# A change to a kernel

A Trainium2 kernel in raw Bass. Each change is traced through the code before it is run; then its result is given, and at the end why.

## The inputs

The reference program's inputs, by name, type and shape:

~~~text
L0_attn_q: float32 [1, 2048, 128]
L0_attn_W_query: float32 [16, 128, 8]
L0_attn_W_key: float32 [16, 128, 8]
L0_attn_W_val: float32 [16, 128, 8]
L0_attn_W_out: float32 [16, 8, 128]
L0_ffn_slot_init: float32 [64, 128]
L0_ffn_slot_scale: float32 [64, 1]
L0_ffn_w1: float32 [64, 256]
L0_ffn_b1: float32 [64]
L0_ffn_w2: float32 [64, 64]
L0_ffn_b2: float32 [64]
L0_ffn_gru_wih: float32 [384, 128]
L0_ffn_gru_whh: float32 [384, 128]
L0_ffn_gru_bih: float32 [384]
L0_ffn_gru_bhh: float32 [384]
L0_ffn_wv: float32 [128, 128]
L0_ffn_bv: float32 [128]
L0_ffn_wo: float32 [128, 128]
L0_ffn_bo: float32 [128]
L0_ffn_tau: float32 [1]
L0_c: float32 [1, 128]
L0_wmod: float32 [128, 768]
L1_attn_Wq: float32 [128, 128]
L1_attn_Wk: float32 [128, 128]
L1_attn_Wv: float32 [128, 128]
L1_attn_Wb: float32 [128]
L1_attn_ln_g: float32 [128]
L1_attn_ln_b: float32 [128]
L1_ffn_gate_w: float32 [64, 128]
L1_ffn_gate_b: float32 [64]
L1_ffn_expert_w: float32 [64, 128, 128]
L1_ffn_expert_b: float32 [64, 128]
L1_c: float32 [1, 128]
L1_wmod: float32 [128, 768]
L2_attn_Wr: float32 [128, 128]
L2_attn_Wk: float32 [128, 128]
L2_attn_Wv: float32 [128, 128]
L2_attn_Wo: float32 [128, 128]
L2_attn_W1: float32 [512, 128]
L2_attn_b1: float32 [512]
L2_attn_W2: float32 [128, 512]
L2_attn_b2: float32 [128]
L2_attn_ln1_g: float32 [128]
L2_attn_ln1_b: float32 [128]
L2_attn_ln2_g: float32 [128]
L2_attn_ln2_b: float32 [128]
L2_ffn_CB: float32 [128, 128]
L2_ffn_SCB: float32 [128]
L2_ffn_bias: float32 [128]
L2_c: float32 [1, 128]
L2_wmod: float32 [128, 768]
L3_attn_wq: float32 [128, 128]
L3_attn_wk: float32 [128, 128]
L3_attn_wv: float32 [128, 128]
L3_attn_wgq: float32 [128, 64]
L3_attn_wgk: float32 [128, 64]
L3_attn_wgv: float32 [128, 64]
L3_attn_r_out_w: float32 [64, 128]
L3_attn_gate_local_w: float32 [16, 8]
L3_attn_gate_remote_w: float32 [16, 8]
L3_attn_w_out: float32 [128, 128]
L3_ffn_centroids: float32 [8, 128]
L3_ffn_ln_g: float32 [128]
L3_ffn_ln_b: float32 [128]
L3_ffn_w1: float32 [8, 128, 512]
L3_ffn_b1: float32 [8, 512]
L3_ffn_w2: float32 [8, 512, 128]
L3_ffn_b2: float32 [8, 128]
L3_c: float32 [1, 128]
L3_wmod: float32 [128, 768]
~~~

## The kernel

This version passes the check below. Parts that the changes do not touch are left out, as marked.

~~~python
from contextlib import ExitStack
from itertools import accumulate
import numpy as np
import concourse.bass as bass
from concourse import mybir
F32 = mybir.dt.float32
BF16 = mybir.dt.bfloat16
I32 = mybir.dt.int32
U32 = mybir.dt.uint32
ALU = mybir.AluOpType
ACT = mybir.ActivationFunctionType
AX_X = mybir.AxisListType.X
P = 128
S = 2048
NT = S // P
BANK = 512
NC4 = S // BANK
LN_EPS = 1e-5
SHIFT_A, SCALE_A, GATE_A, SHIFT_B, SCALE_B, GATE_B = range(6)
class Chain:
    def __init__(self, eng, sem):
        self.eng, self.sem, self.n = eng, sem, 0
# ... lines 23 to 27 left out
    def __call__(self, ins):
        self.mark(ins)
        self.wait()
class Stage:
    def __init__(self, nc, name):
        self.nc, self.name, self.ctx = nc, name, ExitStack()
# ... lines 34 to 38 left out
    def sb(self, name, shape, dt=F32):
        return self.ctx.enter_context(self.nc.sbuf_tensor(f"{self.name}_{name}", shape, dt))
    def ps(self, name, shape, dt=F32):
        return self.ctx.enter_context(self.nc.psum_tensor(f"{self.name}_{name}", shape, dt))
    def sem(self, name):
        return self.nc.alloc_semaphore(f"{self.name}_{name}")
# ... lines 45 to 56 left out
def bcast(ap, *shape):
    return ap.broadcast_to(list(shape))
def c4(j):
    return slice(j * BANK, (j + 1) * BANK)
def c1(t):
    return slice(t * P, (t + 1) * P)
# ... lines 63 to 69 left out
        ones = st.sb("ones", [P, P])
        ps = st.ps("ps", [P, 7, BANK])
# ... lines 72 to 83 left out
            def _(sp):
                sp.dma_start(c_cols[:], d["c_cols"]).then_inc(c_loaded, 16)
                for l in range(4):
                    sp.dma_start(wmod[:, l, :], d["wmod"][:, l, :]).then_inc(wmod_loaded[l], 16)
            @block.scalar
            def _(act):
                act.dma_start(g.x[:], d["x"].rearrange("(t p) f -> p t f", p=P)).then_inc(x_loaded, 16)
                act.dma_start(g.ident[:], d["ident"]).then_inc(x_loaded, 16)
                act.wait_ge(c_loaded, 16)
                act.activation(sig[:], c_cols[:], ACT.Sigmoid).then_inc(sig_done, 1)
                act.wait_ge(x_loaded, 32)
# ... lines 95 to 130 left out
    def __init__(self, st, layer):
        self.layer = layer
        self.floor = st.sb("gate_floor", [P, 2, P])
        self.sign = st.sb("gate_sign", [P, 2, P])
        self.step = st.sem("rows_finish")
    def __call__(self, pool, g):
        link = Chain(pool, self.step)
# ... lines 138 to 145 left out
def stage_norm(nc, g, name, src, normed, turned=None, scale_col=None, shift_col=None, beside=None):
# ... lines 147 to 153 left out
        ps = st.ps("ps", [P, 4, BANK])
# ... lines 155 to 161 left out
            def _(pool):
                if beside is not None:
                    beside(pool, g)
# ... lines 165 to 184 left out
            def _(pe):
                for t in range(NT if turned is not None else 0):
                    pe.wait_ge(tile_normed, t + 1)
                    mm = pe.transpose(ps[:, t // 4, c1(t % 4)], normed[:, t, :], g.ident[:])
                    if t % 4 == 3:
                        mm.then_inc(bank_full, 1)
            @block.scalar
            def _(act):
                act.wait_ge(var_ready, 1)
                act.activation(std[:], var[:], ACT.Sqrt).then_inc(std_ready, 1)
                for j in range(NC4 if turned is not None else 0):
                    act.wait_ge(bank_full, j + 1)
                    act.activation(turned[:, c4(j)], ps[:, j, :], ACT.Identity, bias=shift_col, scale=scale_col)
# ... lines 198 to 201 left out
def adaln(nc, g, layer, scale, shift, also=None):
    with Stage(nc, f"rows{layer}{scale}") as st:
# ... lines 204 to 210 left out
        stage_norm(nc, g, f"ada{layer}{scale}", g.x, g.xn, g.hT, mod_col(g, layer, scale), mod_col(g, layer, shift),
                   beside)
L0_H, L0_K = 16, 8
GROUP = 4
# ... lines 215 to 221 stand in the diff
MASK_BIG = -1e30
LOWEST = float(np.finfo(np.float32).min)
# ... lines 224 to 226 left out
def rest_parts(link, eng, parts, rest, full, done):
# ... lines 228 to 240 stand in the diff
        k = st.sb("k", [P, S])
        rest = st.sb("rest", [P, S])
        pool_rest = st.sb("pool_rest", [P, POOL_COLS.stop - POOL_COLS.start])
        ps = st.ps("ps", [P, 8, BANK])
# ... lines 245 to 247 left out
        v_filled = st.sem("v_filled")
# ... lines 249 to 264 stand in the diff
                        sp.wait_ge(pool_parts_done, 1)
                    for i in range(3):
                        sp.dma_start(dram[i], parts[i][:]).then_inc(stored, 16)
# ... lines 268 to 281 left out
            def _(act):
# ... lines 283 to 288 left out
                for j in range(NC4):
                    act.wait_ge(v_done, j + 1)
                    for t in range(4):
                        act.activation(V_aug[:, 4 * j + t, :, 0:L0_K],
                                       ps[:, j, c1(t)].rearrange("p (h k) -> p h k", h=L0_H), ACT.Identity)
# ... lines 294 to 300 stand in the diff
                    dve.wait_ge(parts_done, n + 1)
            @block.gpsimd
            def _(pool):
                pool.memset(V_aug[:, :, :, L0_K + 1:], 0.0).then_inc(v_filled, 1)
                pool.memset(V_aug[:, :, :, L0_K:L0_K + 1], 1.0).then_inc(v_filled, 1)
                pool.wait_ge(chunk_read, 2 * NC4)
                rest_parts(Chain(pool, pool_chain), pool, [p[:, POOL_COLS] for p in kp], pool_rest[:], k[:, POOL_COLS],
# ... lines 308 to 314 stand in the diff
        half_negmax = st.sb("half_negmax", [P, 2, NT, 2])
        negmax = st.sb("negmax", [P, NT])
        rest = st.sb("rest", [P, NT])
        nm = st.sb("nm", [P, 2, 3, NT], BF16)
        nm_rows = st.sb("nm_rows", [3 * NT, 2, P], BF16)
        pv_sb = st.sb("pv_sb", [P, 2, BANK])
        rden = st.sb("rden", [P, 4, NC4])
        ident16 = loads["ident16"]
        ps_m = st.ps("ps_m", [P, 2, 2 * BANK])
        ps_sv = st.ps("ps_sv", [P, 4, BANK])
        ps_s = ps_sv[:, 0:3, :]
        ps_v = ps_sv[:, 3, :]
# ... lines 327 to 330 left out
        loaded = [st.sem(f"loaded{b}") for b in range(HEAD_BUFS)]
        scored = [st.sem("scored_low"), st.sem("scored_high")]
        expd = st.sem("expd")
        pv_done = st.sem("pv_done")
        pv_copied = st.sem("pv_copied")
        m_filled = st.sem("m_filled")
        m_read = st.sem("m_read")
        nm_ready = st.sem("nm_ready")
        nm_placed = [st.sem("nm_placed0"), st.sem("nm_placed1")]
# ... lines 340 to 344 left out
        turns, place = [], {}
        negate_before = {}
        copy_before = {}
        plan = {}
# ... lines 349 to 376 left out
        with st.block() as block:
# ... lines 378 to 401 left out
            def _(pe):
# ... lines 403 to 430 left out
                def values(h, kt, part):
# ... lines 432 to 434 left out
                    for c in range(NC4):
                        if part == 0:
                            pe.wait_ge(expd, (h * NT + kt) * NC4 + c + 1)
# ... lines 438 to 444 left out
                for n in range(2 * NT):
                    t, half = n // 2, n % 2
                    if n >= 4:
                        pe.wait_ge(first_read, n - 3)
                    for i in range(2):
                        at = slice(HALF_ROWS * i, HALF_ROWS * i + TERMS)
                        pe.matmul(first_scores[n % 4][:, i * BANK:(i + 1) * BANK], Q[at, 0, c1(t)],
                                  K[at, 0, c4(2 * half + i)], start=True, stop=True).then_inc(first_filled, 1)
                pe.wait_ge(first_read, 2 * NT)
# ... lines 454 to 459 stand in the diff
                        todo = list(plan[h, kt])
                        for pair in range(2):
                            n = (h * NT + kt) * NC4 + 2 * pair
                            if n >= 2:
                                pe.wait_ge(expd, n - 1)
                            for i in range(2):
                                at = slice(HALF_ROWS * i, HALF_ROWS * i + WITH_MAX)
                                pe.matmul(ps_s[:, (n + i) % 3, :], K[at, h % HEAD_BUFS, c1(kt)],
                                          Q[at, h % HEAD_BUFS, c4(2 * pair + i)], start=True,
                                          stop=True).then_inc(scored[i], 1)
# ... lines 470 to 497 left out
                def copy_values(h):
                    dve.wait_ge(pv_done, NT * (h + 1))
                    if h >= 2:
                        dve.wait_ge(m_filled, filled_by[place["pv", h - 2]])
                    dve.tensor_copy(pv_sb[:, h % 2, :], ps_v).then_inc(pv_copied, 1)
# ... lines 503 to 529 left out
def stage_project_out(nc, loads, w_name, g, name, O, gate_row):
    with Stage(nc, name) as st:
        w = loads[w_name]
        OT = st.sb("OT", [P, S])
        ps_t = st.ps("ps_t", [P, 4, BANK])
# ... lines 535 to 539 left out
        with st.block() as block:
# ... lines 541 to 554 left out
            def _(act):
                for j in range(NC4):
                    act.wait_ge(turned, j + 1)
                    act.activation(OT[:, c4(j)], ps_t[:, j, :], ACT.Identity).then_inc(copied, 1)
# ... lines 559 to 566 left out
def layer0_attention(nc, d, g):
    with Stage(nc, "l0") as st:
        for_parts = Loads(nc, d, st, "parts", "l0_wqkv")
# ... lines 570 to 586 stand in the diff
    with Stage(nc, "l0route") as st:
# ... lines 588 to 603 left out
        ps_m = st.ps("ps_m", [P, BANK])
# ... lines 605 to 654 left out
            def _(pool):
                pool.memset(alphaT[SLOTS:SLOTS + 1, :], 1.0).then_inc(ones_row, 1)
                pool.wait_ge(ones_row, 1)
# ... lines 658 to 701 left out
        ones = st.sb("ones", [P, SLOTS])
# ... lines 703 to 715 left out
        ps_t = st.ps("ps_t", [P, BANK])
# ... lines 717 to 736 left out
            def _(sp):
                sp.wait_ge(loads.done, loads.all)
                sp.dma_start(out_w[SLOTS:SLOTS + 1, :], loads["l0_bo"][:]).then_inc(bo_placed, 16)
# ... lines 740 to 776 left out
            def _(act):
                act.wait_ge(gates_done, 1)
                act.activation(rz[:], ps_g[:, 0:256], ACT.Sigmoid).then_inc(rz_ready, 1)
                act.wait_ge(n_in, 1)
                act.activation(n[:], hn[:], ACT.Tanh).then_inc(n_ready, 1)
# ... lines 782 to 915 left out
        ps_t = st.ps("ps_t", [P, 2, BANK])
# ... lines 917 to 927 left out
        m_done = st.sem("m_done")
# ... lines 929 to 1060 left out
        ps_v = st.ps("ps_v", [P, 2, BANK])
        ps_s = st.ps("ps_s", [P, BANK])
# ... lines 1063 to 1088 left out
            def _(act):
                for c in range(NT):
                    act.wait_ge(o_done, c + 1)
                    act.activation(O[:, c, :], ps_o[:, c % 2, 0:P], ACT.Identity).then_inc(o_copied, 1)
# ... lines 1093 to 1116 left out
            def _(pool):
                pool.wait_ge(rows_ready, 1)
                pool.tensor_tensor(g.x[:], g.x[:], bcast(shift[:].unsqueeze(1), P, NT, P), ALU.add)\
                    .then_inc(shifted, 1)
                pool.wait_ge(shifted, 1)
# ... lines 1122 to 1138 left out
        O = st.sb("O", [P, NT, P])
# ... lines 1140 to 1158 left out
        ones = st.sb("ones", [P, P], BF16)
        ones_row = st.sb("ones_row", [P, EXPERTS])
        not_yet = loads["not_yet"]
# ... lines 1162 to 1169 left out
        place = st.sb("place", [P, EXPERTS, NT])
# ... lines 1171 to 1261 left out
        ps_t = st.ps("ps_t", [P, 2, BANK])
# ... lines 1263 to 1363 left out
def layer1_experts(nc, d, g):
    sorted_in = nc.dram_tensor("l1_sorted_in", [GANGS * GANG, P], F32, kind="Internal").ap()
    sorted_out = nc.dram_tensor("l1_sorted_out", [GANGS * GANG, P], F32, kind="Internal").ap()
    with Stage(nc, "l1ffn") as st:
        W = st.sb("W", [P, EXPERTS, P])
        zeros = st.sb("zeros", [P, P])
# ... lines 1370 to 1418 left out
    link = Chain(dve, m.step)
    link.mark(dve.memset(m.shifted[:], 0.0))
    link(dve.memset(m.count[:], 0.0))
    for _ in range(passes - 1):
# ... lines 1423 to 1429 left out
        link = Chain(dve, m.step)
# ... lines 1431 to 1444 left out
def stage_l2_mix(nc, loads, g, h_tm, r):
    with Stage(nc, "l2mix") as st:
        w = loads["l2_wrkvo"]
        X = st.sb("X", [P, 3, S])
# ... lines 1449 to 1453 left out
        ps = st.ps("ps", [P, 8, BANK])
# ... lines 1455 to 1476 left out
            def _(act):
                for n in range(3 * NC4):
                    act.wait_ge(in_done, n + 1)
                    act.activation(tokens_of(X_steps, LENGTH, n // NC4, n % NC4), by_chunk(ps[:, n % 8, :], LENGTH),
                                   ACT.Identity, scale=0.5).then_inc(in_copied, 1)
# ... lines 1482 to 1523 left out
        ps = st.ps("ps", [P, 8, BANK])
# ... lines 1525 to 1568 left out
        ps = st.ps("ps", [P, 4, BANK])
        ps_t = st.ps("ps_t", [P, 4, BANK])
# ... lines 1571 to 1592 left out
            def _(act):
                act.wait_ge(bias_ready, 1)
                act.wait_ge(h2_done, 1)
                for j in range(NC4):
                    act.activation(tokens_of(in_steps, OUT_LENGTH, 0, j), by_chunk(ps[:, j, :], OUT_LENGTH),
                                   ACT.Identity, scale=0.5, bias=half_b[:]).then_inc(h2_copied, 1)
# ... lines 1599 to 1619 left out
def layer2_spiking(nc, d, g):
    with Stage(nc, "l2") as st:
# ... lines 1622 to 1633 left out
        X = st.sb("X", [P, 4, S])
# ... lines 1635 to 1640 left out
        loads = Loads(nc, d, st, "product", "l2_CBT", "l2_SCB", "l2_bias")
# ... lines 1642 to 1646 left out
        ps = st.ps("ps", [P, 4, BANK])
# ... lines 1648 to 1653 left out
            def _(pe):
                pe.wait_ge(loads.done, loads.all)
                for t in range(NT):
                    mm = pe.matmul(ps[:, t // 4, c1(t % 4)], g.hT[:, c1(t)], w[:], start=True, stop=True)
                    if t % 4 == 3:
                        mm.then_inc(done, 1)
            @block.gpsimd
            def _(pool):
                pool.wait_ge(rows_ready, 1)
                pool.tensor_tensor(g.x[:], g.x[:], bcast(bias[:].unsqueeze(1), P, NT, P), ALU.add).then_inc(shifted, 1)
                pool.wait_ge(shifted, 1)
# ... lines 1665 to 1681 left out
WINDOW = 32
# ... lines 1683 to 1693 stand in the diff
# ... lines 1694 to 1699 left out
        ident16 = loads["ident16"]
# ... lines 1701 to 1706 left out
        probs = st.sb("probs", [P, PROBS, LAT_H, LATENTS])
        top = st.sb("top", [P, 2, LAT_H])
        den = st.sb("den", [P, 2, LAT_H])
        rden = st.sb("rden", [P, 2, LAT_H])
        PT = st.sb("PT", [P, 2, BANK])
        ps_a = st.ps("ps_a", [P, 4, BANK])
        ps_t = st.ps("ps_t", [P, 2, BANK])
# ... lines 1714 to 1724 left out
        scored = st.sem("scored")
        sub_ready = st.sem("sub_ready")
        expd = st.sem("expd")
# ... lines 1728 to 1734 left out
        with st.block() as block:
            @block.sync
            def _(sp):
                sp.wait_ge(stored, 16 * 6)
                for grp in range(2):
                    load_group(sp, Q, K, q_parts, k_parts, grp, group_loaded)
# ... lines 1741 to 1832 left out
            def _(dve):
# ... lines 1834 to 1845 left out
                for t in range(NT + 3):
                    if t < NT:
                        b = t % 2
                        dve.wait_ge(scored, t + 1)
                        s3 = ps_a[:, t % 4, :].rearrange("p (h n) -> p h n", h=LAT_H)
                        link(dve.tensor_reduce(top[:, b, :], s3, AX_X, ALU.max))
                        if t >= 2:
                            dve.wait_ge(expd, t - 1)
                        dve.tensor_tensor(sc[:, b], s3, bcast(top[:, b, :].unsqueeze(2), P, LAT_H, LATENTS),
                                          ALU.subtract).then_inc(sub_ready, 1)
                    if 1 <= t <= NT:
                        b, pb = (t - 1) % 2, (t - 1) % PROBS
                        dve.wait_ge(expd, t)
                        link(dve.tensor_reduce(den[:, b, :], probs[:, pb], AX_X, ALU.add))
                        if t >= 3:
                            dve.wait_ge(p_ready, t - 2)
                        dve.reciprocal(rden[:, b, :], den[:, b, :]).then_inc(rden_ready, 1)
# ... lines 1863 to 1878 stand in the diff
        nm_rows = st.sb("nm_rows", [3 * NT, GROUP, P], BF16)
# ... lines 1880 to 2072 stand in the diff
        remote_scaled = st.sem("remote_scaled")
        local_scaled = st.sem("local_scaled")
        heads = lambda ap: ap.rearrange("p t (h k) -> p (t h) k", k=L3_K)
        gate = lambda i: bcast(gates[:, i, :, :].rearrange("p t h -> p (t h)").unsqueeze(2), P, NT * L3_H, L3_K)
        with st.block() as block:
            @block.gpsimd
            def _(pool):
                pool.tensor_tensor(heads(gated[:]), heads(rem[:]), gate(1), ALU.mult)\
                    .then_inc(remote_scaled, 1)
                pool.wait_ge(remote_scaled, 1)
            @block.vector
            def _(dve):
                dve.tensor_tensor(heads(O[:]), heads(O[:]), gate(0), ALU.mult).then_inc(local_scaled, 1)
                dve.wait_ge(local_scaled, 1)
                dve.wait_ge(remote_scaled, 1)
                dve.tensor_tensor(O[:], O[:], gated[:], ALU.add)
def layer3_attention(nc, d, g):
    q_parts = nc.dram_tensor("l3_q_parts", [3, P, S], BF16, kind="Internal").ap()
    k_parts = nc.dram_tensor("l3_k_parts", [3, P, S], BF16, kind="Internal").ap()
# ... lines 2092 to 2116 stand in the diff
CAP = S // E3
# ... lines 2118 to 2120 left out
def stage_l3_select(nc, loads, nT, slot):
    with Stage(nc, "l3sel") as st:
        cent = loads["l3_centT"]
        multiples = loads["multiples"]
        before = loads["before"]
        not_yet = loads["not_yet"]
        ones = st.sb("ones", [P, P], BF16)
# ... lines 2128 to 2134 left out
        key = st.sb("key", [P, NT])
# ... lines 2136 to 2152 left out
        ps_s = st.ps("ps_s", [P, BANK])
        ps_c = st.ps("ps_c", [P, 2, BANK])
        ones_ready = st.sem("ones_ready")
        scored = st.sem("scored")
# ... lines 2157 to 2260 left out
        ones = st.sb("ones", [1, P])
# ... lines 2262 to 2266 left out
        ps_t = st.ps("ps_t", [P, 2, BANK])
# ... lines 2268 to 2386 left out
            def _(dve):
                affine(dve, dve_step, slice(0, SPLIT))
            @block.gpsimd
            def _(pool):
                affine(pool, pool_step, slice(SPLIT, NT))
def layer3_experts(nc, d, g):
    sorted_in = nc.dram_tensor("sorted_in", [S, P], F32, kind="Internal").ap()
    sorted_out = nc.dram_tensor("sorted_out", [S, P], F32, kind="Internal").ap()
# ... lines 2395 to 2410 left out
def program(nc, d, out, stages=None):
    with ExitStack() as ctx:
        g = Persistent()
        def sb(name, shape, dt=F32):
            return ctx.enter_context(nc.sbuf_tensor(name, shape, dt))
# ... lines 2416 to 2419 left out
        g.hT = sb("hT", [P, S])
        g.mod_rows = sb("mod_rows", [P, 4, 6, P])
        g.mod_cols = sb("mod_cols", [P, 24])
        g.ident = sb("ident_sb", [P, P])
        g.out = out
        stage_setup(nc, d, g)
        for layer_part in (stages or ALL_STAGES):
            with nc.cleanup_on_exit():
# ... lines 2428 to 2435 stand in the diff
    a = {k: np.asarray(v) for k, v in inp.items()}
    heads = lambda w: w.transpose(1, 0, 2).reshape(P, P)
    d = {
        "x": a["L0_attn_q"][0],
        "c_cols": np.concatenate([a[f"L{l}_c"] for l in range(4)], 0).T,
# ... lines 2441 to 2447 stand in the diff
    w1T = a["L0_ffn_w1"].T
    d.update({
        "l0_b1": a["L0_ffn_b1"][:, None], "l0_w1T": np.stack([w1T[:P], w1T[P:]], 1),
# ... lines 2451 to 2471 left out
    d.update({
# ... lines 2473 to 2476 left out
        "l2_ln1cols": np.stack([a["L2_attn_ln1_g"], a["L2_attn_ln1_b"]], 1),
        "l2_ln2g": rows(a["L2_attn_ln2_g"]), "l2_ln2b": rows(a["L2_attn_ln2_b"]),
# ... lines 2479 to 2487 stand in the diff
        "l3_wg": np.stack([a[f"L3_attn_wg{n}"] for n in "qkv"], 1),
        "l3_r_out": a["L3_attn_r_out_w"], "l3_wout": a["L3_attn_w_out"],
# ... lines 2490 to 2497 stand in the diff
        "l3_w2": a["L3_ffn_w2"].reshape(E3, 4, P, P).transpose(2, 0, 1, 3),
        "l3_b1": a["L3_ffn_b1"].reshape(E3, 4, P).transpose(2, 0, 1), "l3_b2": a["L3_ffn_b2"][None],
        "before": bits16(i < j),
# ... lines 2501 to 2518 left out
~~~

## The check

Each version is built for the chip and then run in the instruction-level simulator with its race detector on. The run must end, and the outputs must be finite and agree with the reference within bounds. A version can fail by a data race, a semaphore race, a deadlock, NaN or inf, wrong values, a read of memory that it has not written, or a refusal by the build. The simulator fills memory that was never written with NaN and refuses most reads of bytes that still belong to an earlier tile.

## Change 1, to the kernel above

~~~diff
--- before.py
+++ after.py
@@ -215,7 +215,6 @@
 SPLITS_Q = (0, 0, 1, 0, 1, 2)
 SPLITS_K = (0, 1, 0, 2, 1, 0)
 HEAD_BUFS = 3
-MAX_ROW = 64
 HALF_ROWS = 64
 TERMS = 6 * L0_K
 WITH_MAX = TERMS + 3
@@ -228,13 +227,7 @@
     link(eng.tensor_tensor(rest, full, parts[0], ALU.subtract))
     link(eng.tensor_copy(parts[1], rest))
     eng.tensor_tensor(parts[2], rest, parts[1], ALU.subtract).then_inc(done, 1)
-class ClearOperand:
-    def __init__(self, st, operand):
-        self.operand, self.cleared = operand, st.sem("operand_cleared")
-    def __call__(self, pool, g):
-        pool.memset(self.operand[:].bitcast(F32), 0.0).then_inc(self.cleared, 1)
-        pool.wait_ge(self.cleared, 1)
-def stage_project_parts(nc, loads, w_name, g, name, V_aug, q, qp, kp, K, ones_rows, ones_at, drams=(), stored=None):
+def stage_project_parts(nc, loads, w_name, g, name, V_aug, q, qp, kp, drams=(), stored=None):
     POOL_COLS = slice(1280, S)
     with Stage(nc, name) as st:
         w = loads[w_name]
@@ -249,16 +242,10 @@
         pool_parts_done = st.sem("pool_parts_done")
         pool_chain = st.sem("pool_chain")
         parts_done = st.sem("parts_done")
-        cleared = st.sem("cleared")
-        ones_placed = st.sem("ones_placed")
         chain = st.sem("chain")
         with st.block() as block:
             @block.sync
             def _(sp):
-                sp.wait_ge(cleared, 1)
-                for row in ones_at:
-                    sp.dma_start(K[row:row + 3], ones_rows).then_inc(ones_placed, 16)
-                sp.wait_ge(ones_placed, 16 * len(ones_at))
                 for n, (parts, dram) in enumerate(zip((qp, kp), drams)):
                     sp.wait_ge(parts_done, n + 1)
                     if n == 1:
@@ -294,7 +281,6 @@
             @block.vector
             def _(dve):
                 link = Chain(dve, chain)
-                dve.memset(K[:].bitcast(F32), 0.0).then_inc(cleared, 1)
                 for n, (parts, full, cols) in enumerate(((qp, q, slice(0, S)), (kp, k, slice(0, POOL_COLS.start)))):
                     dve.wait_ge(chunk_read, NC4 * (n + 1))
                     rest_parts(link, dve, [p[:, cols] for p in parts], rest[:, cols], full[:, cols], parts_done)
@@ -308,7 +294,7 @@
                            pool_parts_done)
                 pool.wait_ge(pool_parts_done, 1)
                 pool.wait_ge(v_filled, 2)
-def stage_l0_attend(nc, loads, g, V_aug, qp, kp, Q, K, O):
+def stage_l0_attend(nc, loads, g, V_aug, qp, kp, Q, K, ones_placed, O):
     LEAD = 4
     with Stage(nc, "l0att") as st:
         probs = st.sb("probs", [P, 2, NC4, BANK])
@@ -454,6 +440,7 @@
                 for kt in range(LEAD):
                     for what in plan[-1, kt]:
                         run(what)
+                pe.wait_ge(ones_placed, 2 * 16)
                 for h in range(L0_H):
                     pe.wait_ge(nm_placed[h % 2], 2 * 16 * (h // 2 + 1))
                     for kt in range(NT):
@@ -570,17 +557,20 @@
         for_attend = Loads(nc, d, st, "attend", "ident16")
         for_out = Loads(nc, d, st, "out", "l0_wout")
         Q = st.sb("Q", [P, HEAD_BUFS, S], BF16)
+        K = st.sb("K", [P, HEAD_BUFS, S], BF16)
+        ones_placed = st.sem("ones_placed")
+        for half in range(2):
+            at = HALF_ROWS * half + TERMS
+            nc.sync.dma_start(K[at:at + 3], d["ones_l0"]).then_inc(ones_placed, 16)
         adaln(nc, g, 0, SCALE_A, SHIFT_A)
         O = st.sb("O", [P, NT, P])
         V_aug = st.sb("V_aug", [P, NT, L0_H, 32])
-        K = st.sb("K", [P, HEAD_BUFS, S], BF16)
         qp = [st.sb(f"qp{i}", [P, S], BF16) for i in range(3)]
         kp = [st.sb(f"kp{i}", [P, S], BF16) for i in range(3)]
         with Stage(nc, "l0q") as st_q:
             q = st_q.sb("q", [P, S])
-            stage_project_parts(nc, for_parts, "l0_wqkv", g, "l0proj", V_aug, q, qp, kp, K,
-                                d["ones_l0"], (TERMS, HALF_ROWS + TERMS))
-        stage_l0_attend(nc, for_attend, g, V_aug, qp, kp, Q, K, O)
+            stage_project_parts(nc, for_parts, "l0_wqkv", g, "l0proj", V_aug, q, qp, kp)
+        stage_l0_attend(nc, for_attend, g, V_aug, qp, kp, Q, K, ones_placed, O)
         stage_project_out(nc, for_out, "l0_wout", g, "l0out", O, mod_row(g, 0, GATE_A))
 SLOTS, TOPK, HID = 64, 8, 64
 def stage_l0_route(nc, loads, g, alpha, alphaT, w):
@@ -1683,11 +1673,26 @@
 SPAN = P + WINDOW
 L3_H, L3_K = 16, 8
 LAT_H, LAT_K, LATENTS = 8, 8, 64
+GROUP_BUFS = 3
+BLOCKS = 8
+MASK_ROWS = 2 * WINDOW + BLOCKS
+L3_TERMS = MASK_ROWS + 6 * L3_K
+L3_WITH_MAX = L3_TERMS + 3
 def load_group(sp, Q, K, q_parts, k_parts, grp, loaded):
     for r in range(6):
         for operand, dram, part, at in ((Q, q_parts, SPLITS_Q[r], 0), (K, k_parts, SPLITS_K[r], WINDOW)):
             src = dram[part, GROUP * L3_K * grp:GROUP * L3_K * (grp + 1), :].rearrange("(h k) t -> k h t", k=L3_K)
-            sp.dma_start(operand[L3_K * r:L3_K * (r + 1), grp % 2, :, at:at + S], src).then_inc(loaded[grp % 2], 16)
+            row = MASK_ROWS + L3_K * r
+            sp.dma_start(operand[grp % GROUP_BUFS][row:row + L3_K, :, at:at + S], src)\
+              .then_inc(loaded[grp % GROUP_BUFS], 16)
+CONSTANT_ROWS = 16 * 5
+def load_constant_rows(sp, d, Q, K, buf, placed):
+    for operand, name in ((Q, "local_mask_q"), (K, "local_mask_k")):
+        sp.dma_start(operand[buf][0:MASK_ROWS], bcast(d[name].unsqueeze(1), MASK_ROWS, GROUP, S + WINDOW))\
+          .then_inc(placed, 16)
+    sp.dma_start(K[buf][L3_TERMS:L3_WITH_MAX], d["ones_l3"]).then_inc(placed, 16)
+    sp.dma_start(K[buf][MASK_ROWS:L3_TERMS, :, 0:WINDOW], d["zeros_l3"][0:L3_TERMS - MASK_ROWS]).then_inc(placed, 16)
+    sp.dma_start(Q[buf][MASK_ROWS:L3_WITH_MAX, :, S:S + WINDOW], d["zeros_l3"]).then_inc(placed, 16)
 def stage_l3_latent(nc, loads, g, q, rem, gates, Q, K, q_parts, k_parts, stored, group_loaded):
     PROBS = 3
     with Stage(nc, "l3lat") as st:
@@ -1863,16 +1868,11 @@
                     if t >= 3:
                         dve.wait_ge(rem_done, t - 2)
                         dve.tensor_copy(rem[:, t - 3, :], ps_r[:, (t - 3) % 2, 0:P]).then_inc(rem_copied, 1)
-def stage_l3_local(nc, loads, g, V_aug, Q, K, q_parts, k_parts, loaded, O):
+def stage_l3_local(nc, d, loads, g, V_aug, Q, K, q_parts, k_parts, loaded, constants_placed, O):
     NG = L3_H // GROUP
-    FIRST, PACE = 6, 2
-    ahead = lambda t: range(PACE * (t - FIRST), PACE * (t - FIRST + 1)) if FIRST <= t < FIRST + NT // PACE else ()
-    NEGATE = FIRST + NT // PACE
+    TURN_BUFS, SCORE_BUFS = 3, 3
     with Stage(nc, "l3loc") as st:
-        mask_q = loads["mask_q"]
-        mask_k = loads["mask_k"]
         ident16 = loads["ident16"]
-        maxima = st.sb("maxima", [P, NT, GROUP])
         negmax = st.sb("negmax", [P, GROUP, NT])
         rest = st.sb("rest", [P, GROUP, NT])
         nm = st.sb("nm", [P, GROUP, 3, NT], BF16)
@@ -1880,193 +1880,183 @@
         probs = st.sb("probs", [P, 3, GROUP, SPAN])
         pv_sb = st.sb("pv_sb", [P, 2, BANK])
         rden = st.sb("rden", [P, 4, GROUP])
-        ps_m = st.ps("ps_m", [P, 2, BANK])
-        ps_s = st.ps("ps_s", [P, 4, BANK])
-        ps_v = st.ps("ps_v", [P, BANK])
-        ps_t = st.ps("ps_t", [P, BANK])
-        cleared = st.sem("cleared")
+        ps_m = st.ps("ps_m", [P, TURN_BUFS, BANK])
+        ps_s = st.ps("ps_s", [P, SCORE_BUFS, BANK])
+        ps_v = st.ps("ps_v", [P, 2, BANK])
         m_done = st.sem("m_done")
         m_read = st.sem("m_read")
         nm_ready = st.sem("nm_ready")
-        nm_turned = st.sem("nm_turned")
-        nm_rows_ready = st.sem("nm_rows_ready")
         nm_placed = st.sem("nm_placed")
         scored = st.sem("scored")
         expd = st.sem("expd")
         pv_done = st.sem("pv_done")
         pv_copied = st.sem("pv_copied")
-        pv_turned = st.sem("pv_turned")
-        o_ready = st.sem("o_ready")
         chain = st.sem("chain")
         heads2 = lambda ap: ap.rearrange("p (h c) -> p h c", h=2)
+        maxima_at = {(0, t): [(1, 10 + t)] for t in range(6)}
+        maxima_at.update({(0, 8 + t): [(2, t)] for t in range(8)})
+        maxima_at.update({(1, t): [(2, 8 + t)] for t in range(8)})
+        maxima_at.update({(2, 2 + t): [(3, 2 * t), (3, 2 * t + 1)] for t in range(8)})
+        nm_at = {(0, 7): 1, (1, 9): 2, (2, 11): 3}
+        turns, place, plan, before = [], {}, {}, {}
+        def add(what):
+            place[what] = len(turns)
+            turns.append(what)
+        def add_maxima(grp, t):
+            for half in range(2):
+                add(("max", grp, t, half))
+            if t == NT - 1:
+                before.setdefault(len(turns), []).append(("negate", grp))
+        for t in range(NT):
+            add_maxima(0, t)
+        for t in range(10):
+            add_maxima(1, t)
+            if t == 1:
+                add(("nm", 0))
+        plan["lead"] = list(turns)
+        for grp in range(NG):
+            for t in range(NT):
+                at = len(turns)
+                n = NC4 * grp + (t - 5) // 4
+                if t % 4 == 1 and n >= 0:
+                    before.setdefault(len(turns), []).append(("copy", n))
+                if t % 4 == 2 and n >= 0 and t != 2 or t == 2 and grp >= 1:
+                    add(("pv", NC4 * grp + (t - 6) // 4))
+                for m in maxima_at.get((grp, t), ()):
+                    add_maxima(*m)
+                if (grp, t) in nm_at:
+                    add(("nm", nm_at[grp, t]))
+                plan[grp, t] = turns[at:]
+        before.setdefault(len(turns), []).append(("copy", NC4 * NG - 1))
+        add(("pv", NC4 * NG - 1))
         with st.block() as block:
             @block.sync
             def _(sp):
+                load_group(sp, Q, K, q_parts, k_parts, 2, loaded)
+                load_constant_rows(sp, d, Q, K, 2, constants_placed)
                 for grp in range(NG):
-                    if grp >= 2:
-                        sp.wait_ge(scored, (grp - 1) * NT)
-                        load_group(sp, Q, K, q_parts, k_parts, grp, loaded)
-                        sp.wait_ge(cleared, grp - 1)
-                    sp.wait_ge(nm_rows_ready, grp + 1)
+                    if grp == 2:
+                        sp.wait_ge(scored, 2 * NT)
+                        load_group(sp, Q, K, q_parts, k_parts, 3, loaded)
+                    sp.wait_ge(m_read, place["nm", grp] + 1)
                     for h in range(GROUP):
-                        sp.dma_start(Q[MAX_ROW:MAX_ROW + 3, grp % 2, h, 0:S], nm_rows[:, h, :]).then_inc(nm_placed, 16)
-            @block.gpsimd
-            def _(pool):
-                for grp in range(2, NG):
-                    pool.wait_ge(scored, (grp - 1) * NT)
-                    pool.memset(Q[MAX_ROW:MAX_ROW + 3, grp % 2, :, :], 0.0).then_inc(cleared, 1)
+                        sp.dma_start(Q[grp % GROUP_BUFS][L3_TERMS:L3_WITH_MAX, h, 0:S], nm_rows[:, h, :])\
+                          .then_inc(nm_placed, 16)
             @block.tensor
             def _(pe):
                 pe.wait_ge(loads.done, loads.all)
-                def maxima_of(grp, t):
-                    par = grp % 2
-                    if t == 0:
-                        pe.wait_ge(loaded[par], 16 * 12 * (grp // 2 + 1))
-                        if grp >= 2:
-                            pe.wait_ge(cleared, grp - 1)
-                    for half in range(2):
-                        n = 2 * (NT * grp + t) + half
-                        if n >= 2:
-                            pe.wait_ge(m_read, n - 1)
-                        dst = ps_m[:, n % 2, 0:2 * SPAN]
-                        pe.matmul(dst, ident16[:], bcast(mask_q[:, min(t, 1), :, :], P, 2, SPAN), start=True,
-                                  stop=False)
-                        for i in range(2):
-                            h = 2 * half + i
-                            mm = pe.matmul(dst[:, i * SPAN:(i + 1) * SPAN], Q[:, par, h, c1(t)],
-                                           K[:, par, h, t * P:t * P + SPAN], start=False, stop=(i == 1))
-                        mm.then_inc(m_done, 1)
-                def turn_maxima(grp):
-                    pe.wait_ge(nm_ready, grp + 1)
-                    if grp >= 1:
-                        pe.wait_ge(o_ready, NC4 * (grp - 1) + 3)
+                def run(what):
+                    i = place[what]
+                    if i >= TURN_BUFS:
+                        pe.wait_ge(m_read, i - TURN_BUFS + 1)
+                    dst = ps_m[:, i % TURN_BUFS, :]
+                    if what[0] == "max":
+                        _, grp, t, half = what
+                        if t == 0 and half == 0:
+                            pe.wait_ge(loaded[grp % GROUP_BUFS], 16 * 12 * (grp // GROUP_BUFS + 1))
+                            pe.wait_ge(constants_placed, CONSTANT_ROWS * min(max(grp + 1, 2), GROUP_BUFS))
+                        for k in range(2):
+                            h = 2 * half + k
+                            mm = pe.matmul(dst[:, k * SPAN:(k + 1) * SPAN], Q[grp % GROUP_BUFS][0:L3_TERMS, h, c1(t)],
+                                           K[grp % GROUP_BUFS][0:L3_TERMS, h, t * P:t * P + SPAN], start=True,
+                                           stop=True)
+                    elif what[0] == "nm":
+                        pe.wait_ge(nm_ready, what[1] + 1)
+                        for h in range(GROUP):
+                            mm = pe.transpose(dst[0:3 * NT, h * 64:h * 64 + 64].bitcast(BF16),
+                                              nm[:, h, :, :].rearrange("p s t -> p (s t)"), ident16[:])
+                    else:
+                        n = what[1]
+                        pe.wait_ge(pv_copied, n + 1)
+                        for k in range(4):
+                            mm = pe.transpose(dst[:, c1(k)], pv_sb[:, n % 2, c1(k)], g.ident[:])
+                    mm.then_inc(m_done, 1)
+                def values(n):
+                    grp, t = n // NT, n % NT
+                    pe.wait_ge(expd, 2 * (n + 1))
+                    if t % 4 == 0 and n >= 8:
+                        pe.wait_ge(pv_copied, n // 4 - 1)
                     for h in range(GROUP):
-                        mm = pe.transpose(ps_t[0:3 * NT, h * 64:h * 64 + 64].bitcast(BF16),
-                                          nm[:, h, :, :].rearrange("p s t -> p (s t)"), ident16[:])
-                    mm.then_inc(nm_turned, 1)
-                def values(grp, t):
-                    n = NT * grp + t
-                    pe.wait_ge(expd, n + 1)
-                    if t % 4 == 0 and n >= 4:
-                        pe.wait_ge(pv_copied, n // 4)
-                    for h in range(GROUP):
-                        out = ps_v[32 * h:32 * h + 32, c1(t % 4)]
+                        out = ps_v[32 * h:32 * h + 32, n // 4 % 2, c1(t % 4)]
                         mm = pe.matmul(out, V_aug[:, t, GROUP * grp + h, :], probs[:, n % 3, h, 0:P], start=True,
                                        stop=(t == 0), skip_group_check=True)
                     if t >= 1:
                         for h in range(GROUP):
-                            out = ps_v[32 * h:32 * h + 32, c1(t % 4)]
+                            out = ps_v[32 * h:32 * h + 32, n // 4 % 2, c1(t % 4)]
                             mm = pe.matmul(out[:, 0:WINDOW], V_aug[:, t - 1, GROUP * grp + h, :],
                                            probs[:, (n - 1) % 3, h, P:SPAN], start=False, stop=True,
                                            skip_group_check=True)
                     mm.then_inc(pv_done, 1)
-                def turn_values(n):
-                    pe.wait_ge(pv_copied, n + 1)
+                for what in plan["lead"]:
+                    run(what)
+                for n in range(NG * NT):
+                    grp, t = n // NT, n % NT
+                    if t == 0:
+                        pe.wait_ge(nm_placed, 16 * GROUP * (grp + 1))
+                    for half in range(2):
+                        u = 2 * n + half
+                        if u >= SCORE_BUFS:
+                            pe.wait_ge(expd, u - SCORE_BUFS + 1)
+                        for k in range(2):
+                            h = 2 * half + k
+                            mm = pe.matmul(ps_s[:, u % SCORE_BUFS, k * SPAN:(k + 1) * SPAN],
+                                           K[grp % GROUP_BUFS][0:L3_WITH_MAX, h, WINDOW + t * P:WINDOW + (t + 1) * P],
+                                           Q[grp % GROUP_BUFS][0:L3_WITH_MAX, h, t * P:t * P + SPAN], start=True,
+                                           stop=True)
+                        mm.then_inc(scored, 1)
+                    for what in plan[grp, t]:
+                        run(what)
                     if n >= 1:
-                        pe.wait_ge(o_ready, n)
-                    if n % NC4 == NC4 - 1 and n // NC4 + 1 < NG:
-                        pe.wait_ge(nm_rows_ready, n // NC4 + 2)
-                    elif n == 0:
-                        pe.wait_ge(nm_rows_ready, 1)
-                    for i in range(4):
-                        mm = pe.transpose(ps_t[:, c1(i)], pv_sb[:, n % 2, c1(i)], g.ident[:])
-                    mm.then_inc(pv_turned, 1)
-                for t in range(NT):
-                    maxima_of(0, t)
-                turn_maxima(0)
-                for grp in range(NG):
-                    pe.wait_ge(nm_placed, 16 * GROUP * (grp + 1))
-                    par = grp % 2
-                    for t in range(NT + 1):
-                        if grp + 1 < NG:
-                            for m in ahead(t)[:1]:
-                                maxima_of(grp + 1, m)
-                            if t == NT - 1:
-                                turn_maxima(grp + 1)
-                        if t < NT:
-                            n = NT * grp + t
-                            if n >= 2:
-                                pe.wait_ge(expd, n - 1)
-                            for half in range(2):
-                                dst = ps_s[:, 2 * (n % 2) + half, 0:2 * SPAN]
-                                pe.matmul(dst, ident16[:], bcast(mask_k[:], P, 2, SPAN), start=True, stop=False)
-                                for i in range(2):
-                                    h = 2 * half + i
-                                    mm = pe.matmul(dst[:, i * SPAN:(i + 1) * SPAN],
-                                                   K[:, par, h, WINDOW + t * P:WINDOW + (t + 1) * P],
-                                                   Q[:, par, h, t * P:t * P + SPAN], start=False, stop=(i == 1))
-                            mm.then_inc(scored, 1)
-                        if grp + 1 < NG:
-                            for m in ahead(t)[1:]:
-                                maxima_of(grp + 1, m)
-                        if t >= 1:
-                            values(grp, t - 1)
-                        if t >= 6 and (t - 6) % 4 == 0:
-                            turn_values(NC4 * grp + (t - 6) // 4)
-                    turn_values(NC4 * grp + NC4 - 1)
+                        values(n - 1)
+                values(NG * NT - 1)
+                run(("pv", NC4 * NG - 1))
             @block.scalar
             def _(act):
-                for n in range(NG * NT):
-                    act.wait_ge(scored, n + 1)
+                for u in range(2 * NG * NT):
+                    n, half = u // 2, u % 2
+                    act.wait_ge(scored, u + 1)
                     if n >= 3:
                         act.wait_ge(pv_done, n - 1)
-                    b = 2 * (n % 2)
-                    act.activation(probs[:, n % 3, :, :].rearrange("p (b h) c -> p b (h c)", b=2),
-                                   ps_s[:, b:b + 2, 0:2 * SPAN], ACT.Exp).then_inc(expd, 1)
+                    act.activation(probs[:, n % 3, 2 * half:2 * half + 2, :].rearrange("p h c -> p (h c)"),
+                                   ps_s[:, u % SCORE_BUFS, 0:2 * SPAN], ACT.Exp).then_inc(expd, 1)
             @block.vector
             def _(dve):
                 link = Chain(dve, chain)
-                def maxima_of(grp, t):
-                    for half in range(2):
-                        n = 2 * (NT * grp + t) + half
-                        dve.wait_ge(m_done, n + 1)
-                        dve.tensor_reduce(maxima[:, t, 2 * half:2 * half + 2], heads2(ps_m[:, n % 2, 0:2 * SPAN]),
-                                          AX_X, ALU.max).then_inc(m_read, 1)
                 def negate(grp):
-                    dve.wait_ge(m_read, 2 * NT * (grp + 1))
-                    link(dve.tensor_scalar(negmax[:], maxima[:].rearrange("p t h -> p h t"), -1.0, None, ALU.mult))
+                    dve.wait_ge(m_read, place["max", grp, NT - 1, 1] + 1)
                     if grp >= 1:
-                        dve.wait_ge(nm_turned, grp)
+                        dve.wait_ge(m_done, place["nm", grp - 1] + 1)
                     splits_of(link, dve, [nm[:, :, i, :] for i in range(3)], rest[:], negmax[:], nm_ready)
-                def copy_maxima(grp):
-                    dve.wait_ge(nm_turned, grp + 1)
-                    if grp >= 1:
-                        dve.wait_ge(nm_placed, 16 * GROUP * grp)
-                    dve.tensor_copy(nm_rows[:], ps_t[0:3 * NT, 0:4 * 64].bitcast(BF16).rearrange(
-                        "p (h q) -> p h q", h=GROUP)).then_inc(nm_rows_ready, 1)
                 def copy_values(n):
                     dve.wait_ge(pv_done, 4 * (n + 1))
                     if n >= 2:
-                        dve.wait_ge(pv_turned, n - 1)
-                    dve.tensor_copy(pv_sb[:, n % 2, :], ps_v[:]).then_inc(pv_copied, 1)
-                def values_of(n):
-                    grp, c = n // NC4, n % NC4
-                    dve.wait_ge(pv_turned, n + 1)
-                    v = ps_t[:, 0:BANK].rearrange("p (t h k) -> p t h k", t=4, h=GROUP)
-                    link(dve.reciprocal(rden[:], v[:, :, :, L3_K]))
-                    o = O[:, 4 * c:4 * c + 4, L3_K * GROUP * grp:L3_K * GROUP * (grp + 1)].rearrange(
-                        "p t (h k) -> p t h k", k=L3_K)
-                    dve.tensor_tensor(o, v[:, :, :, 0:L3_K], bcast(rden[:].unsqueeze(3), P, 4, GROUP, L3_K),
-                                      ALU.mult).then_inc(o_ready, 1)
-                for t in range(NT):
-                    maxima_of(0, t)
-                negate(0)
-                copy_maxima(0)
-                for grp in range(NG):
-                    for t in range(NT):
-                        if grp + 1 < NG:
-                            for m in ahead(t):
-                                maxima_of(grp + 1, m)
-                            if t == NEGATE:
-                                negate(grp + 1)
-                        if t >= 4 and t % 4 == 0:
-                            copy_values(NC4 * grp + t // 4 - 1)
-                        if t >= 6 and t % 4 == 2:
-                            values_of(NC4 * grp + t // 4 - 1)
-                    if grp + 1 < NG:
-                        copy_maxima(grp + 1)
-                    copy_values(NC4 * grp + NC4 - 1)
-                    values_of(NC4 * grp + NC4 - 1)
+                        dve.wait_ge(m_done, place["pv", n - 2] + 1)
+                    dve.tensor_copy(pv_sb[:, n % 2, :], ps_v[:, n % 2, :]).then_inc(pv_copied, 1)
+                for i, what in enumerate(turns):
+                    for action, number in before.get(i, ()):
+                        (negate if action == "negate" else copy_values)(number)
+                    if what[0] == "max" and what[2] == 0 and what[3] == 0 and what[1] >= 1:
+                        dve.wait_ge(nm_ready, what[1])
+                    dve.wait_ge(m_done, i + 1)
+                    src = ps_m[:, i % TURN_BUFS, :]
+                    if what[0] == "max":
+                        _, grp, t, half = what
+                        dve.tensor_reduce(negmax[:, 2 * half:2 * half + 2, t], heads2(src[:, 0:2 * SPAN]), AX_X,
+                                          ALU.max, negate=True).then_inc(m_read, 1)
+                    elif what[0] == "nm":
+                        grp = what[1]
+                        if grp >= 1:
+                            dve.wait_ge(nm_placed, 16 * GROUP * grp)
+                        dve.tensor_copy(nm_rows[:], src[0:3 * NT, 0:4 * 64].bitcast(BF16).rearrange(
+                            "p (h q) -> p h q", h=GROUP)).then_inc(m_read, 1)
+                    else:
+                        grp, c = what[1] // NC4, what[1] % NC4
+                        v = src[:, 0:BANK].rearrange("p (t h k) -> p t h k", t=4, h=GROUP)
+                        link(dve.reciprocal(rden[:], v[:, :, :, L3_K]))
+                        o = O[:, 4 * c:4 * c + 4, L3_K * GROUP * grp:L3_K * GROUP * (grp + 1)].rearrange(
+                            "p t (h k) -> p t h k", k=L3_K)
+                        dve.tensor_tensor(o, v[:, :, :, 0:L3_K], bcast(rden[:].unsqueeze(3), P, 4, GROUP, L3_K),
+                                          ALU.mult).then_inc(m_read, 1)
 def stage_l3_mix(nc, O, rem, gates):
     with Stage(nc, "l3mix") as st:
         gated = st.sb("gated", [P, NT, P])
@@ -2092,25 +2082,31 @@
     with Stage(nc, "l3") as st:
         for_parts = Loads(nc, d, st, "parts", "l3_wqkv")
         for_latent = Loads(nc, d, st, "latent", "l3_wg", "l3_r_out", "head_rows", "l3_gates", "lat_causal", "ident16")
-        for_local = Loads(nc, d, st, "local", "mask_q", "mask_k", "ident16")
+        for_local = Loads(nc, d, st, "local", "ident16")
         for_out = Loads(nc, d, st, "out", "l3_wout")
-        Q = st.sb("Q", [P, 2, GROUP, S + WINDOW], BF16)
-        adaln(nc, g, 3, SCALE_A, SHIFT_A, ClearOperand(st, Q))
+        Q = [st.sb(f"Q{b}", [P, GROUP, S + WINDOW], BF16) for b in range(2)]
+        K = [st.sb(f"K{b}", [P, GROUP, WINDOW + S], BF16) for b in range(2)]
+        constants_placed = st.sem("constants_placed")
+        for b in range(2):
+            load_constant_rows(nc.sync, d, Q, K, b, constants_placed)
+        adaln(nc, g, 3, SCALE_A, SHIFT_A)
         V_aug = st.sb("V_aug", [P, NT, L3_H, 32])
         rem = g.xn
         gates = st.sb("gates", [P, 2, NT, L3_H])
-        K = st.sb("K", [P, 2, GROUP, WINDOW + S], BF16)
-        loaded = [st.sem("loaded0"), st.sem("loaded1")]
+        loaded = [st.sem(f"loaded{b}") for b in range(GROUP_BUFS)]
         stored = st.sem("stored")
         with Stage(nc, "l3q") as st_q:
             q = st_q.sb("q", [P, S])
             qp = [st_q.sb(f"qp{i}", [P, S], BF16) for i in range(3)]
             kp = [st_q.sb(f"kp{i}", [P, S], BF16) for i in range(3)]
-            stage_project_parts(nc, for_parts, "l3_wqkv", g, "l3proj", V_aug, q, qp, kp, K,
-                                d["ones_l3"], (MAX_ROW,), (q_parts, k_parts), stored)
+            stage_project_parts(nc, for_parts, "l3_wqkv", g, "l3proj", V_aug, q, qp, kp,
+                                (q_parts, k_parts), stored)
             stage_l3_latent(nc, for_latent, g, q, rem, gates, Q, K, q_parts, k_parts, stored, loaded)
-        O = st.sb("O", [P, NT, P])
-        stage_l3_local(nc, for_local, g, V_aug, Q, K, q_parts, k_parts, loaded, O)
+        O = g.hT[:].rearrange("p (t f) -> p t f", t=NT)
+        with Stage(nc, "l3kq") as st_kq:
+            Q.append(st_kq.sb("Q2", [P, GROUP, S + WINDOW], BF16))
+            K.append(st_kq.sb("K2", [P, GROUP, WINDOW + S], BF16))
+            stage_l3_local(nc, d, for_local, g, V_aug, Q, K, q_parts, k_parts, loaded, constants_placed, O)
         stage_l3_mix(nc, O, rem, gates)
         stage_project_out(nc, for_out, "l3_wout", g, "l3out", O, mod_row(g, 3, GATE_A))
 E3, F3 = 8, 512
@@ -2428,8 +2424,8 @@
                 layer_part(nc, d, g)
 ALL_STAGES = [layer0_attention, layer0_slots, layer1_delta, layer1_experts,
               layer2_spiking, layer2_product, layer3_attention, layer3_experts]
-BF16_CONSTANTS = ("ident16", "lat_causal", "mask_q", "mask_k", "before", "not_yet",
-                  "ones_l0", "ones_l3")
+BF16_CONSTANTS = ("ident16", "lat_causal", "local_mask_q", "local_mask_k", "before", "not_yet",
+                  "ones_l0", "ones_l3", "zeros_l3")
 def lay_out(inp):
     def bits16(constant):
         return (constant.astype(np.float32).view(np.uint32) >> 16).astype(np.uint16)
@@ -2441,7 +2437,8 @@
         "wmod": np.stack([a[f"L{l}_wmod"] for l in range(4)], 1),
         "ident": np.eye(P, dtype=np.float32),
         "ident16": bits16(np.eye(P)),
-        "ones_l0": bits16(np.ones((3, HEAD_BUFS, S))), "ones_l3": bits16(np.ones((3, 2, GROUP, WINDOW + S))),
+        "ones_l0": bits16(np.ones((3, HEAD_BUFS, S))), "ones_l3": bits16(np.ones((3, GROUP, WINDOW + S))),
+        "zeros_l3": bits16(np.zeros((L3_WITH_MAX - MASK_ROWS, GROUP, WINDOW))),
         "l0_wqkv": np.stack([heads(a[f"L0_attn_W_{n}"]) for n in ("query", "key", "val")], 1),
         "l0_wout": a["L0_attn_W_out"].reshape(P, P),
     }
@@ -2479,9 +2476,10 @@
         "l2_CBT": a["L2_ffn_CB"].T, "l2_SCB": rows(a["L2_ffn_SCB"]), "l2_bias": rows(a["L2_ffn_bias"]),
     })
     neg = lambda seen: bits16(np.where(seen, 0.0, MASK_BIG))
-    c = np.arange(SPAN)[None, :]
-    seen_q = (c > i) & (c <= i + WINDOW)
-    seen_k = (c >= i) & (c < i + WINDOW)
+    key, query = np.arange(-WINDOW, S), np.arange(S + WINDOW)
+    place, parity = np.arange(2 * WINDOW)[:, None] % WINDOW, np.arange(2 * WINDOW)[:, None] // WINDOW
+    block = np.arange(BLOCKS)[:, None]
+    in_block, after = query // WINDOW % 2 == parity, query // WINDOW - block
     tokens = i + P * np.arange(NT)[None, :]
     d.update({
         "l3_wqkv": np.stack([a[f"L3_attn_w{n}"] for n in "qkv"], 1),
@@ -2490,8 +2488,11 @@
         "l3_gates": np.stack([a["L3_attn_gate_local_w"].reshape(P), a["L3_attn_gate_remote_w"].reshape(P)], 1),
         "head_rows": (i // L3_K == np.arange(L3_H)[None, :]).astype(np.float32),
         "lat_causal": neg(np.arange(LATENTS)[None, None, :] <= tokens[:, :, None] // (S // LATENTS)),
-        "mask_q": neg(np.stack([seen_q & (c >= WINDOW), seen_q], 1)[:, :, None, :]),
-        "mask_k": neg(seen_k[:, None, :]),
+        "local_mask_k": bits16(np.concatenate([
+            (key % WINDOW == place) & (key // WINDOW % 2 == parity) & (key >= 0),
+            (key // WINDOW % BLOCKS == block) | (key < 0)], 0)),
+        "local_mask_q": neg(np.concatenate([
+            np.where(in_block, query % WINDOW >= place, query % WINDOW < place), after % BLOCKS < 2], 0)),
         "l3_centT": a["L3_ffn_centroids"].T,
         "l3_lncols": np.stack([a["L3_ffn_ln_g"], a["L3_ffn_ln_b"]], 1),
         "l3_w1": a["L3_ffn_w1"].transpose(1, 0, 2),
~~~

### Trace

1. Hunks in order.
- Constants: `MAX_ROW` goes.
- `ClearOperand` goes. `stage_project_parts` loses K, its memset and the ones DMA, with the waits on `cleared` and `ones_placed`.
- `stage_l0_attend`: PE gains `wait_ge(ones_placed, 2 * 16)`.
- `layer0_attention`: K is allocated before `adaln`, and two ones DMAs go out before it.
- Layer 3 constants: `MASK_ROWS` 72, `L3_TERMS` 120, `L3_WITH_MAX` 123. `load_group` uses three buffers; `load_constant_rows` is new.
- `stage_l3_local`: one `turns` list over a three-bank `ps_m`, three-bank `ps_s`, two-bank `ps_v`.
- `layer3_attention`: Q and K become lists, `O` is a view of `g.hT`, and Q2/K2 live in `l3kq`.
- Host data: new masks and `zeros_l3`.

2. Layer 0, K is no longer cleared. Is an unwritten row read? Scores read rows 0:51 and 64:115. Ones fill 48:51 and 112:115; the parts supply the 48 term rows of each half. The first pass reads only `TERMS` rows. The ones are needed first in the head loop, after `pe.wait_ge(ones_placed, 2 * 16)`, the total of both DMAs. Closed.

3. Layer 3 rows. Parts go to `72 + 8r`, r = 0..5, so 72:120. Masks fill 0:72, ones fill K 120:123, zeros fill K 72:120 columns 0:32 and Q 72:123 columns 2048:2080. Q 120:123 columns 0:2048 come from `nm_rows`. Maxima read 0:120, scores 0:123. `zeros_l3` has 51 rows, the K slice takes 48. Every operand byte has a writer.

4. Mask values. A key in the query's own block is seen when `query % 32 >= place`, one in the previous block when `query % 32 < place`: 32 keys in total. Within a tile the block difference runs from -3 to 4, so modulo 8 only differences 0 and 1 give 0 or 1. Keys below zero meet eight ones, six against -1e30, so they are masked. Unmasked entries add exact zeros. Query columns past S have zero terms and zero maxima, so they stay finite. Closed.

5. Space. PSUM: 3 + 3 + 2 = 8 banks of 8. SBUF: Q2 and K2 take 2 * 4 * 2080 * 2 = 33280 bytes against 8192 + 6 * 4096 = 32768 freed with `l3q`. O no longer costs 8192 and the ring stage is about 14 KiB, so growth is small.

6. The turn ring. Turn i waits for `m_read >= i - 2`, so bank i % 3 has been read by turn i - 3. DVE walks the same `turns`. The lead is 32 maxima of group 0, then group 1 tiles 0..9 with `nm 0` after tile 1. `negate(0)` precedes turn 32. Group 1 tiles 10..15 run at (0,0..5), `nm 1` at (0,7), group 2 at (0,8..15) and (1,0..7), `nm 2` at (1,9), group 3 at (2,2..9), `nm 3` at (2,11). Each `nm` follows its maxima. Is `negmax` overwritten early? The first maximum of a later group waits `nm_ready >= grp`. Closed.

7. Values. At (0,5) copy 0 needs `pv_done >= 4`; values 0..3 are issued by iteration 4. At (1,1) copy 3 needs 16; values 15 is issued in iteration 16. The last copy, 15, needs 64, issued by `values(NG * NT - 1)` before `run(("pv", 15))`. Bank reuse at n = 8 waits `pv_copied >= 1`. Copy n waits for the transpose of n - 2 before rewriting `pv_sb`. No cycle appears.

8. Scores. Unit u waits `expd >= u - 2`, so its bank is free. For u = 2n + 1 that is the first half of n - 1. ACT at tile n waits `pv_done >= n - 1`, covering values 0..n-2, the last readers of `probs[n % 3]`. At n = 63 the wait is 62, which PE has already issued. Closed.

9. `rden` is single and late pv turns are adjacent. Is its rewrite ordered after the multiply? Each pv turn follows a `copy_values` behind the earlier multiply on the strict-FIFO DVE queue; PE waits on `pv_copied` and DVE on `m_done`. No failure found.

10. Group 3 reload. SP waits `scored >= 32`, two per tile for group 0, before writing buffer 0. PE then waits `loaded[0] >= 384`; its earlier wait for 192 was met before. `nm_placed` rises 64 per group, and the next four DMAs need an `nm` turn that PE issues after its previous wait. Closed.

11. `constants_placed`. `layer3_attention` issues buffers 0 and 1: ten DMAs, 160 counts. The local stage then has SP run `load_group(..., 2, loaded)` and `load_constant_rows(sp, d, Q, K, 2, constants_placed)`: five more DMAs, up to 240. PE waits `CONSTANT_ROWS * min(max(grp + 1, 2), GROUP_BUFS)`: 160, 160, 240, 240.
Can buffer 2's counts help meet 160? SP must know that the first 160 arrived before it issues buffer 2. SP's waits on that path are on `parts_done`, `pool_parts_done` and `stored`, none on `constants_placed`. The semaphore is new and is passed only to the local stage, so left-out unchanged code of the projection and latent stages cannot name it.

12. Does queue order or a stage boundary close it? The Trainium skill's page on DMA bandwidth and descriptors says completion is not FIFO per issuing engine, and that two DMAs in flight on one semaphore can fill each other's count. The `stored >= 96` wait counts other DMAs only. The block's exit lines are left out; the printed code crosses blocks with DMAs in flight and guards them by semaphores (`ones_placed` in layer 0, `loaded` in layer 3), so a boundary is not shown to collect them.

13. Consequence. With, say, 144 counts from buffers 0 and 1 and 16 from buffer 2, PE's wait for 160 passes. Waiting 160 even for group 0 separates buffer 0 from 1, but no wait on `constants_placed` separates those two from buffer 2. The early DMAs have long had time to land, so values would probably be right; the missing order is what a race detector reports.

14. Other places: hT's earlier readers belong to finished stages, and SP waited for `stored` before Q2/K2 reuse the parts' bytes. Forecast: the ring, masks and space hold; the first fault is the shared `constants_placed` count, a semaphore race at PE's first maxima wait. The remaining doubt is whether a boundary or the detector's queue model orders the early DMAs.

Verdict before the run: it fails with a semaphore race (chance of passing: 32 in 100).

### Result

The version failed with a semaphore race.

~~~text
SemaphoreRace: SP (I-18240) increments semaphore 116:l3_constants_placed from 160 to 176 and is not ordered after PE (I-18283)'s wait for it >= 160, which can be met by SP (I-17278) (incremented it to 16), SP (I-17279) (incremented it to 32), SP (I-17280) (incremented it to 48), SP (I-17281) (incremented it to 64), SP (I-17282) (incremented it to 80), SP (I-17283) (incremented it to 96), SP (I-17284) (incremented it to 112), SP (I-17285) (incremented it to 128), SP (I-17286) (incremented it to 144), SP (I-17287) (incremented it to 160) and also by SP (I-17279) (incremented it to 32), SP (I-17280) (incremented it to 48), SP (I-17281) (incremented it to 64), SP (I-17282) (incremented it to 80), SP (I-17283) (incremented it to 96), SP (I-17284) (incremented it to 112), SP (I-17285) (incremented it to 128), SP (I-17286) (incremented it to 144), SP (I-17287) (incremented it to 160) and this u
~~~

## Trying a fix

Step 11 found this fault: I-17278 to I-17287 are the ten DMAs for buffers 0 and 1, I-18240 is buffer 2's first, and I-18283 is PE's wait for 160. SP must see 160 before issuing I-18240. The message is cut after "and this u".

~~~diff
--- before.py
+++ after.py
@@ -1934,4 +1934,5 @@
             def _(sp):
                 load_group(sp, Q, K, q_parts, k_parts, 2, loaded)
+                sp.wait_ge(constants_placed, 2 * CONSTANT_ROWS)
                 load_constant_rows(sp, d, Q, K, 2, constants_placed)
                 for grp in range(NG):
~~~

Every increment past 160 now follows the ten counted ones, so PE's wait cannot be met by buffer 2. The ten DMAs were issued earlier and wait for nothing in this block, so no cycle arises; the totals of 160 and 240 stay, and no space is added. The risk is a second fault that the first report hid, such as a data race in the turn ring, in the reused l3q bytes or in the single rden. Chance of passing: 80 in 100.

The patched version passed the check.

The run confirms that SP's wait orders every later increment of `constants_placed`, and no second fault showed; the patched version was not run on a chip. The patch cures the fault. It gives up the overlap of buffer 2's constant-row DMAs with unfinished early ones. "SP must see 160 before issuing I-18240" is too strong: a semaphore for each buffer would also do. No other printed place needs mending.

## Why change 1 failed

With a `>=` wait for DMA increments, an increment that the wait did not count is safe only when it is ordered after the wait or after the increments that the wait counted. The Trainium skill's DMA page gives the hardware ground and observed stale data in one such test program on trn2. For this kernel that is not run, and the early issue makes stale rows improbable. Before the change the masks came in through `Loads`, and SP waited for all of `ones_placed` before going on.

The trace in hindsight. The cause was reached. Step 11 decided it, step 12 supplied the ordering rule, and step 13's 144 + 16 matches the message's second list. Step 11 argued from the semaphore being new that left-out code cannot name it; steps 2 and 12 touched left-out loading and block-exit lines. The result settles step 12's doubt: nothing at the block boundaries orders the early DMAs for the detector. The ring, masks, space and reload of steps 3 to 10 stand unchanged in the patched version, which passed. Step 13's guess that values would probably be right is not run.

To carry over. When prefetch DMAs for several buffers share one semaphore and a consumer waits for a partial total, check that the next buffer's increments are ordered after the increments that make up that total or after the consumer's wait, or that each buffer has its own semaphore.
